# A change to a kernel

A Trainium2 kernel in raw Bass. Each change is traced through the code before it is run; then its result is given, and at the end why.

## The inputs

From the reference program:

~~~python
kernel_name = 'mk_seq_postln_d2_jaxref_r8_f1b02a'
~~~

The reference program's inputs, by name, type and shape:

~~~text
L0_attn_x: float32 [4, 1024, 128]
L0_attn_mask: int32 [4, 256]
L0_attn_Wq: float32 [128, 128]
L0_attn_bq: float32 [128]
L0_attn_Wk: float32 [128, 128]
L0_attn_bk: float32 [128]
L0_attn_Wv: float32 [128, 128]
L0_attn_bv: float32 [128]
L0_attn_Wo: float32 [128, 128]
L0_attn_bo: float32 [128]
L0_ffn_Wq: float32 [128, 2560]
L0_ffn_Wkv: float32 [128, 5120]
L0_ffn_Ws: float32 [128, 40]
L0_ffn_Wd: float32 [128, 40]
L0_ffn_Wo: float32 [64, 640]
L1_attn_Wq: float32 [128, 128]
L1_attn_bq: float32 [128]
L1_attn_Wk: float32 [128, 128]
L1_attn_bk: float32 [128]
L1_attn_Wv: float32 [128, 128]
L1_attn_bv: float32 [128]
L1_attn_Wo: float32 [128, 128]
L1_attn_bo: float32 [128]
L1_ffn_w_r: float32 [128, 1]
L1_ffn_b_r: float32 [1]
L1_ffn_W1: float32 [128, 512]
L1_ffn_b1: float32 [512]
L1_ffn_W2: float32 [512, 128]
L1_ffn_b2: float32 [128]
~~~

## The kernel

This version passes the check below. Parts that the changes do not touch are left out, as marked.

~~~python
import concourse.bass as bass
from concourse import mybir
from contextlib import ExitStack, nullcontext
F32 = mybir.dt.float32
F32R = mybir.dt.float32r
BF16 = mybir.dt.bfloat16
I32 = mybir.dt.int32
ALU = mybir.AluOpType
ACT = mybir.ActivationFunctionType
AX = mybir.AxisListType
P = 128
B, T, D = 4, 1024, 128
NT = T // P
HALF = 512
LN_EPS = 1e-5
H = 16
HD = D // H
ONE = 1
class Steps:
    def __init__(self, eng, sem, base=0):
        self.eng, self.sem, self.base, self.n = eng, sem, base, 0
# ... lines 22 to 25 left out
    def settle(self):
        self.eng.wait_ge(self.sem, self.base + self.n)
# ... lines 28 to 34 left out
def layer_norm_parts(nc, st, y, out, stats, mv, rs, tmp):
    for half in range(2):
        for t in range(4 * half, 4 * half + 4):
            st.done(nc.vector.bn_stats(stats[:, t, :], y[:, t, :]))
        yield
# ... lines 40 to 43 left out
    yield
# ... lines 45 to 49 left out
    for _ in range(3):
# ... lines 51 to 53 left out
        yield
    for half in range(2):
# ... lines 56 to 58 left out
        yield
def layer_norm(nc, st, y, out, stats, mv, rs, tmp):
    st.settle()
    for _ in layer_norm_parts(nc, st, y, out, stats, mv, rs, tmp):
        pass
LN_PARTS = 8
LN_STEPS = 3 * NT + 3 + 9
class Signals:
# ... lines 67 to 69 left out
        def sem(name):
            self.handles.append(self.held.enter_context(self.nc.semaphore(tag + name)))
            return self.handles[-1]
        return sem
    def clear(self, eng):
        numbers = sorted(handle.num for handle in self.handles)
        first = 0
        for n in range(1, len(numbers) + 1):
            if n == len(numbers) or numbers[n] != numbers[n - 1] + 1:
                eng.sem_clear(range(numbers[first], numbers[n - 1] + 1))
                first = n
    def release(self):
        self.held.close()
class Programs:
    def sync(self, body):
        self.sync_body = body
    def gpsimd(self, body):
        self.gpsimd_body = body
    def scalar(self, body):
        self.scalar_body = body
    def tensor(self, body):
        self.tensor_body = body
    def vector(self, body):
        self.vector_body = body
# ... lines 94 to 103 stand in the diff
    pe.wait_ge(judged, 3)
    nc.tensor.matmul(row, good[:, 0:1], ident[:, :], start=True, stop=True).then_inc(judged, 1)
def raise_flag(nc, dve, judged, row, total, count, flag):
    dve.wait_ge(judged, 4)
    nc.vector.reduce_sum(total[0:1, 0:1], row, AX.X).then_inc(judged, 1)
    dve.wait_ge(judged, 5)
    nc.vector.tensor_scalar(flag, total[0:1, 0:1], float(count), None, ALU.is_lt).then_inc(judged, 1)
    dve.wait_ge(judged, 6)
class ExpertFront:
# ... lines 113 to 117 left out
    def __init__(self, nc, ctx, signals, I, tag):
        NH, E, NG = self.NH, self.E, self.NG
        self.nc, self.I, self.tag = nc, I, tag
        held = lambda name, shape: ctx.enter_context(nc.sbuf_tensor(tag + name, shape, F32))
        self.picked, self.xT = held("picked", [P, 2, NT, NH * E]), held("xT", [P, T])
        self.base = self.end = nc.sbuf_base
        sb, sem = self.place, signals.names(tag)
# ... lines 125 to 133 left out
        self.clear, self.x_high, self.x_low, self.steps = map(sem, ("clear", "x_high", "x_low", "steps"))
    def place(self, name, shape, dt=F32):
        tensor = self.nc.alloc_sbuf_tensor_at(self.tag + name, shape, dt, offset=self.end)
# ... lines 137 to 139 left out
        self.end += -(-size // 32) * 32
# ... lines 141 to 155 left out
    def zero_beats(self):
        self.nc.gpsimd.memset(self.beats[:, :, :, :], 0.0).then_inc(self.clear, 1)
# ... lines 158 to 207 left out
def linear_into(nc, x_dram, out, ps, ident, I, place, signals, front):
    ctx = ExitStack()
    with ctx:
        sb = lambda name, shape, dt=F32: ctx.enter_context(nc.sbuf_tensor("a_" + name, shape, dt))
        sem = signals.names("a_")
# ... lines 213 to 268 left out
        def _(sp):
            def load_x(b):
                sp.dma_start(xs[:, b * NT:(b + 1) * NT, :], x_dram[b].rearrange("(t p) c -> p t c", p=P)).then_inc(x_in[b], 16)
            load_x(0)
            sp.dma_start(ident[:, :], I["ident"]).then_inc(ident_in, 16)
            for dst, src in ((wq, "L0_attn_Wq"), (wk, "L0_attn_Wk")):
                sp.dma_start(dst[:, :], I[src]).then_inc(qk_in, 16)
            for dst, src in ((bq, "L0_attn_bq"), (bk, "L0_attn_bk")):
                sp.dma_start(dst[:, :], I[src].rearrange("(p o) -> p o", o=1)).then_inc(qk_in, 16)
            sp.dma_start(wv[:, :, :], I["L0_attn_Wv"]).then_inc(v_in, 16)
            sp.dma_start(bv[:, :], I["L0_attn_bv"]).then_inc(v_in, 16)
            for dst, src in ((heads, "heads"), (spread, "spread")):
                sp.dma_start(dst[:, :], I[src]).then_inc(sel_in, 16)
            sp.dma_start(sel[:, :, :], I["sel"]).then_inc(sel_in, 16)
            sp.dma_start(wo[:, :], I["L0_attn_Wo"]).then_inc(o_in, 16)
            sp.dma_start(bo_all[:, :], I["L0_attn_bo"].rearrange("(o n) -> o n", o=1).broadcast_to([P, D])).then_inc(o_in, 16)
            for b in range(1, B):
                load_x(b)
            front.load_gates(sp)
            for n in range(2):
                front.load_weights(sp, n, n)
# ... lines 290 to 332 left out
        def _(act):
            nc.scalar.preload_act_table(ACT.Exp)
            def piece(n, kind, b, half):
# ... lines 336 to 357 left out
                elif kind == "turn_share":
                    nc.scalar.copy(share_rows[:, cols], bank[0:H, :]).then_inc(used_act, 1)
# ... lines 360 to 382 left out
        def _(pe):
            def piece(n, kind, b, half):
# ... lines 385 to 463 left out
        def _(dve):
# ... lines 465 to 491 left out
            def shares(b):
# ... lines 493 to 496 left out
                nc.vector.tensor_scalar(den[:, :], bank_of(n)[:, 0:NT * H], 1e-6, None, ALU.add).then_inc(used_dve, 1)
# ... lines 498 to 537 left out
            for b in range(B):
                for j in range(NJ):
# ... lines 540 to 546 left out
                    if j == 3 and b:
                        for half in range(2):
                            add_residual(b - 1, half)
                        norm = moment_parts(b - 1)
# ... lines 551 to 555 left out
                    if j == 5 and b == B - 1:
                        front.split_low(dve, 0)
                        dve.wait_ge(*reads(index["gates", b, 1]))
                        dve.wait_ge(front.clear, 1)
# ... lines 560 to 577 left out
def switch_attention(nc, x, out, ps, ident, I, place, signals, past, front, lead, recips, with_max, tag):
# ... lines 579 to 586 left out
    with ctx:
        sb = lambda name, shape, dt=F32: ctx.enter_context(nc.sbuf_tensor(tag + name, shape, dt))
        sem = signals.names(tag)
# ... lines 590 to 618 left out
        w_in, w_low, clear, x_low, steps = front.w_in, front.w_low, front.clear, front.x_low, front.steps
# ... lines 620 to 631 left out
        turn_b, acc_b = ps[:, 2, :], ps[:, 3, :]
# ... lines 633 to 680 left out
        def _(sp):
            if not ready:
                front.load_gates(sp)
                for n in range(2):
                    front.load_weights(sp, n, n)
            for e in range(E):
                at = DH * (e % 2)
                sp.dma_start(wo[at:at + DH, e // 2, :], I["L0_ffn_Wo"][:, e * D:(e + 1) * D]).then_inc(wo_in, 16)
            front.load_weights(sp, 2, 2)
            def batch(b, first, last):
                for h in range(NH):
                    if not (last and h + 3 >= NH):
                        front.load_weights(sp, b * NH + h + 3, (h + 3) % NH)
            batches(sp, batch)
            if lead is not None:
                sp.wait_ge(proj_ps, U * B * NH)
                sp.wait_ge(tok_rdy, TOK0 + NT * B * NH)
                lead.load(sp)
                lead.lay_first(sp)
        @block.gpsimd
        def _(pool):
# ... lines 702 to 706 left out
            nc.gpsimd.memset(ones[:, :], 1.0).then_inc(clear, 1)
# ... lines 708 to 760 left out
        def _(act):
# ... lines 762 to 794 left out
            def copy_acc(n):
                act.wait_ge(pv_done, PV0 + NT * (n + 1))
                act.wait_ge(accT_ps, ACCT0 + n)
                nc.scalar.copy(acc[:, :], acc_b).then_inc(acc_sb, 1)
# ... lines 799 to 889 left out
        def _(pe):
# ... lines 891 to 932 left out
            def turn(n, j):
                for p in range(NT // 2):
                    last = nc.tensor.transpose(turn_b[:, p * P:(p + 1) * P], tok[:, n % 4, j, 2 * p:2 * p + 2, :].rearrange("p a d -> p (a d)"), ident[:, :])
                last.then_inc(turn_ps, 1)
# ... lines 937 to 1080 left out
            pe.wait_ge(clear, 2)
# ... lines 1082 to 1118 left out
        def _(dve):
# ... lines 1120 to 1139 left out
            def reciprocals(n):
                dve.wait_ge(sumT_ps, SUMT0 + n + 1)
                nc.vector.reciprocal(recips[:, bass.ds(n * NT, NT)].rearrange("p (j m) -> p j m", j=4), turn_b[:, 0:2 * P].rearrange("p (m j c) -> p j m c", m=2, j=4)[:, :, :, 0]).then_inc(recip_rdy, 1)
# ... lines 1143 to 1153 left out
            def normalize(n):
# ... lines 1155 to 1157 left out
                nc.vector.tensor_tensor(o[:, :, :].rearrange("p (j f) d -> p f j d", f=2), turn_b.rearrange("p (j f d) -> p f j d", j=4, f=2),
                                        recips[:, bass.ds(n * NT, NT)].rearrange("p (f j) -> p f j", f=2).unsqueeze(3).broadcast_to([P, 2, 4, DH]), ALU.mult).then_inc(o_rdy, 1)
# ... lines 1160 to 1204 left out
            def period(n, b, h, par, before, ahead, start, has_next, projecting, splitting, slots, norm_last, gates_next):
                if gates_next and h == 1:
                    waiting["gates"] = gate_parts(b + 1)
                if norm_last and h == 4:
                    waiting["norm"] = moment_parts(b - 1)
                for p in range(NT // 2):
# ... lines 1211 to 1229 left out
                    if gates_next and (2 <= h <= 5 or h == 1 and p == 3):
                        next(waiting["gates"], None)
                        if h < 5:
                            next(waiting["gates"], None)
                    if norm_last and h in (4, 5) and p % 2:
                        next(waiting["norm"])
# ... lines 1236 to 1241 left out
            dve.wait_ge(clear, 2)
# ... lines 1243 to 1262 left out
def rotary_attention(nc, x, out, ps, ident, I, place, signals, tag):
# ... lines 1264 to 1267 left out
    NP = H // 2
    Z_PIECES = [(kind, half) for half in range(2) for kind in ("turn_out", "project_out")]
    X_PIECES = ([("turn_x", 0), ("turn_x", 1)] + [(kind, half) for kinds in (("q", "q_sw"), ("k", "k_sw")) for half in range(2) for kind in kinds]
                + [("v", 0), ("v", 1)])
    NZ, NX = len(Z_PIECES), len(X_PIECES)
# ... lines 1273 to 1276 left out
    with ctx:
        sb = lambda name, shape, dt=F32: ctx.enter_context(nc.sbuf_tensor(tag + name, shape, dt))
        sem = signals.names(tag)
# ... lines 1280 to 1297 left out
        recips, ok, good, total = sb("recips", [P, B * H * NT]), sb("ok", [P, B * H * NT]), sb("good", [P, 1]), sb("total", [1, 1])
        judged = sem("judged")
# ... lines 1300 to 1302 left out
        w_in, swapped, clear, bias_ps, bias_sb = map(sem, ("w_in", "swapped", "clear", "bias_ps", "bias_sb"))
        x_in, filled, used, rope_steps = map(sem, ("x_in", "filled", "used", "rope_steps"))
# ... lines 1305 to 1308 left out
        acc_b = [ps[:, 4, :], ps[:, 5, :]]
# ... lines 1310 to 1316 left out
        def z_index(b, k):
            return NX + (NZ + NX) * b + k
# ... lines 1319 to 1337 left out
        def _(sp):
# ... lines 1339 to 1358 left out
            sp.wait_ge(clear, 4)
# ... lines 1360 to 1375 left out
        def _(pool):
            pool.sem_inc(vg_rdy, ONE)
            nc.gpsimd.memset(ones[:, :], 1.0).then_inc(clear, 1)
# ... lines 1379 to 1383 left out
            nc.gpsimd.memset(vg[:, :, :, :, :], 0.0).then_inc(clear, 1)
            nc.gpsimd.memset(qpad[:, :, :, :].bitcast(F32), 0.0).then_inc(clear, 1)
            pool.wait_ge(clear, 3)
            nc.gpsimd.memset(vg[:, :, :, :, HD:HD + 1], 1.0).then_inc(clear, 1)
            pool.wait_ge(bias_sb, 3)
            pool.wait_ge(clear, 4)
            def residual(b):
                pool.wait_ge(used, z_index(b, NZ))
                nc.gpsimd.tensor_tensor(xb[:, :, :], x[:, bass.ds(b * NT, NT), :], b_all[:, 1, :].unsqueeze(1).broadcast_to([P, NT, D]), ALU.add).then_inc(xb_rdy, 1)
            def batch(b, first, last):
                pool.wait_ge(used, z_index(b, 0))
# ... lines 1395 to 1403 left out
        def _(act):
            act.sem_inc(exp_rdy, ONE)
            nc.scalar.preload_act_table(ACT.Exp)
            with act.Fori(0, B * NP) as pair:
                for kt in range(NT):
                    step = pair * NT + kt
                    act.wait_ge(pv_done, ONE + VC - 1 + step)
                    for s in range(2):
                        act.wait_ge(score_ps, ONE + SC + 2 * step + s + 1)
                        nc.scalar.activation(probs[:, kt % 2, s, :], score_b[s], ACT.Exp, scale=float(HD) ** -0.5).then_inc(exp_rdy, 1)
        @block.tensor
        def _(pe):
# ... lines 1416 to 1418 left out
            pe.wait_ge(clear, 1)
# ... lines 1420 to 1423 left out
            for j in range(2):
                nc.tensor.matmul(ps[:, 1 + j, 0:D], ones[0:1, 0:P], rows[:, 2 + j, :], start=True, stop=True).then_inc(bias_ps, 1)
            pe.wait_ge(bias_sb, 3)
            def piece(index, kind, half, b):
# ... lines 1428 to 1437 left out
                if kind == "turn_out" and half == 0:
                    pe.wait_ge(ao_rdy, ONE + 2 * NP * (b + 1))
# ... lines 1440 to 1470 left out
            def scores(b, i, first, pieces_before):
# ... lines 1472 to 1476 left out
                if with_max and kt == 0:
                    pe.wait_ge(exp_rdy, ONE + 2 * step)
                    pe.wait_ge(used, z_index(b, 0) + pieces_before)
# ... lines 1480 to 1490 left out
            def products(b, i):
                par, pp, kt, pair = i // STEPS % 2, i // NT % (G // 2), i % NT, i // NT
                pe.wait_ge(exp_rdy, ONE + 2 * (b * BS + i) + 2)
                if kt == 0:
                    pe.wait_ge(acc_sb, ONE + b * NP + max(pair - 1, 0 if isinstance(b, int) and b == 0 else -1))
# ... lines 1496 to 1501 left out
            def turn(b, pair):
                n = b * NP + pair
                pe.wait_ge(acc_sb, ONE + n + 1)
                pe.wait_ge(ao_rdy, ONE + 2 * n)
                for j in range(4):
                    last = nc.tensor.transpose(accT_b[:, j * P:(j + 1) * P], acc[:, pair % 2, j * P:(j + 1) * P], ident[:, :])
                last.then_inc(accT_ps, 1)
            for k, (kind, half) in enumerate(X_PIECES):
                piece(k, kind, half, 0)
            pe.wait_ge(used, NX)
            pe.sem_inc(filled, NZ)
# ... lines 1513 to 1530 left out
        def _(dve):
# ... lines 1532 to 1535 left out
            nc.vector.tensor_copy(b_col[:, :], ps[:, 0, 0:4]).then_inc(bias_sb, 1)
            for j in range(2):
                nc.vector.tensor_copy(b_all[:, j, :], ps[:, 1 + j, 0:D]).then_inc(bias_sb, 1)
            dve.wait_ge(bias_sb, 3)
            dve.wait_ge(w_in, W_IN)
            def piece(index, kind, half, b):
# ... lines 1542 to 1569 left out
            def norm(b):
                dve.wait_ge(used, z_index(b + 1, NZ) if not (isinstance(b, int) and b == B - 1) else z_index(B, NZ) - NX)
                st = Steps(dve, norm_steps, ONE + NORM_STEPS * b)
                layer_norm(nc, st, y, out[:, bass.ds(b * NT, NT), :], stats, mv, rs, tmp)
                st.settle_apart()
                assert st.n == NORM_STEPS, st.n
# ... lines 1576 to 1582 left out
            def copy_acc(b, pair):
                dve.wait_ge(pv_done, ONE + VC + NT * (b * NP + pair + 1))
                nc.vector.tensor_copy(acc[:, pair % 2, :], acc_b[pair % 2]).then_inc(acc_sb, 1)
# ... lines 1586 to 1598 left out
            dve.wait_ge(used, NX)
            dve.sem_inc(used, NZ)
            def batch(b, first, last):
                at = pieces(b, first, last)
                for i in range(BS):
# ... lines 1604 to 1611 left out
                    if i in at:
                        piece(*at[i])
                    if i == NORM_AT and not first:
                        norm(b - 1)
            batches(dve, batch)
            copy_acc(B - 1, NP - 1)
            normalize(B - 1, NP - 1)
            for k, (kind, half) in enumerate(Z_PIECES):
                piece(z_index(B, k) - NX, kind, half, B - 1)
            norm(B - 1)
class ExpertTail:
    PIECES = [("turn", half, c) for half in range(2) for c in range(3)]
    PIECES = PIECES[0:3] + [("project", 0, None)] + PIECES[3:6] + [("project", 1, None)]
# ... lines 1625 to 1630 left out
    def multiply(self, pe, k, bank):
        nc, (kind, half, c) = self.nc, self.PIECES[k]
        if kind == "turn":
# ... lines 1634 to 1638 left out
        else:
            for j in range(4):
                for c, n_rows in enumerate(self.rows):
                    last = nc.tensor.matmul(bank[:, j * P:(j + 1) * P], self.zT[0:n_rows, c, j * P:(j + 1) * P], self.wo[0:n_rows, c, :], start=(c == 0), stop=(c == 2))
        return last
    def take(self, dve, k, bank):
        nc, (kind, half, c) = self.nc, self.PIECES[k]
        if kind == "turn":
# ... lines 1647 to 1652 left out
    def norm(self, dve):
        st = Steps(dve, self.norm_steps)
        layer_norm(self.nc, st, self.y, self.out[:, (B - 1) * NT:B * NT, :], *self.norm_tiles)
        st.settle()
class RotaryLead:
    G = 4
    PIECES = ([("turn_x", 0), ("turn_x", 1)] + [(kind, half) for kinds in (("q", "q_sw"), ("k", "k_sw")) for half in range(2) for kind in kinds]
# ... lines 1660 to 1662 left out
    COUNTS = B * 8 * NT
    def __init__(self, nc, signals, x, ps, ident, I, tag):
        self.nc, self.x, self.I, self.ident, self.bank = nc, x, I, ident, ps[:, 0, :]
        self.base = self.end = nc.sbuf_base
        self.tag = tag
        sem, sb = signals.names(tag), self.place
# ... lines 1669 to 1674 stand in the diff
        self.split = sb("split", [P, 4, T], F32R)
        self.keys = sb("keys", [P, 2, T], F32R)
        self.queries = sb("queries", [P, 2, T], F32R)
        self.vg = [sb("vg0", [P, NT, self.G, 32])]
        self.v = sb("v", [P, B * NT, D])
        self.needs = self.end - 4 * (B - 1) * NT * D
# ... lines 1681 to 1683 left out
        self.needs_later = self.end
        self.heads = nc.dram_tensor(tag + "heads", [B, 2, H, 4, HD, T], F32).ap()
        self.q_in, self.k_in, self.v_in, self.clear = map(sem, ("q_in", "k_in", "v_in", "clear"))
        self.filled, self.used, self.rope_steps = map(sem, ("filled", "used", "rope_steps"))
        self.vg_rdy, self.laid_out, self.laid_first = map(sem, ("vg_rdy", "laid_out", "laid_first"))
        self.staged = [sem("staged0"), sem("staged1")]
    def place(self, name, shape, dt=F32):
        tensor = self.nc.alloc_sbuf_tensor_at(self.tag + name, shape, dt, offset=self.end)
# ... lines 1692 to 1694 left out
        self.end += -(-size // 32) * 32
# ... lines 1696 to 1698 left out
        I, b_col, b_all = self.I, self.b_col, self.b_all
# ... lines 1700 to 1717 left out
    def lay_out(self, sp, b, groups, laid, js=(0, 1)):
# ... lines 1719 to 1734 left out
        kind, half = self.PIECES[k]
# ... lines 1736 to 1740 left out
        if kind in ("q", "q_sw", "k", "k_sw"):
# ... lines 1742 to 1752 left out
        kind, half = self.PIECES[k]
# ... lines 1754 to 1762 left out
        elif kind in ("q", "k"):
# ... lines 1764 to 1774 left out
    def values(self, pool):
        nc, vg = self.nc, self.vg[0]
        pool.sem_inc(self.vg_rdy, ONE)
        nc.gpsimd.memset(vg[:, :, :, :], 0.0).then_inc(self.clear, 1)
        pool.wait_ge(self.clear, 1)
        nc.gpsimd.memset(vg[:, :, :, HD:HD + 1], 1.0).then_inc(self.clear, 1)
        pool.wait_ge(self.clear, 2)
# ... lines 1782 to 1784 left out
def rotary_led(nc, x, ps, ident, place, signals, lead, tail, ahead, recips, flag, tag):
# ... lines 1786 to 1789 left out
    NP = H // 2
    Z_PIECES = [(kind, half) for half in range(2) for kind in ("turn_out", "project_out")]
    X_PIECES = lead.PIECES
    NZ, NX, NE = len(Z_PIECES), len(X_PIECES), len(tail.PIECES)
    TURN = 3
    NORM_AT = 14
    NU = 3
# ... lines 1797 to 1799 left out
    with ctx:
        sb = lead.place
        sem = signals.names(tag)
# ... lines 1803 to 1811 left out
        ok, good, total = sb("ok", [P, lead.COUNTS + B * H * NT]), sb("good", [P, 1]), sb("total", [1, 1])
        lead.kept_from = lead.end
        out = sb("r3", [P, B * NT, D])
        judged = sem("judged")
        clear, filled, used, rope_steps = lead.clear, lead.filled, lead.used, lead.rope_steps
# ... lines 1817 to 1819 left out
        unit_b = [ps[:, 2 * k:2 * k + 2, :] for k in range(NU)]
        acc_b, piece_b = ps[:, 6, :], ps[:, 7, :]
# ... lines 1822 to 1825 left out
        def z_index(b, k):
            return NX + NE - NZ + (NZ + NX) * b + k
# ... lines 1828 to 1845 left out
        def _(sp):
            def stage(b, g):
                sp.wait_ge(score_ps, ONE + SC * (b * NG + g))
                lead.stage(sp, b, g)
            lead.lay_out(sp, 0, (1, NG), laid_out)
            def batch(b, first, last):
                sp.wait_ge(laid_out, ONE + 16 * 8 * (b + 1))
                if not first:
                    stage(b, 0)
                stage(b, 1)
                stage(b, 2)
                if not last:
                    lead.lay_out(sp, b + 1, (0, NG), laid_out, (0,))
                stage(b, 3)
                if not last:
                    lead.lay_out(sp, b + 1, (0, NG), laid_out, (1,))
            batches(sp, batch)
            ahead(sp)
        @block.gpsimd
        def _(pool):
            nc.gpsimd.memset(vg[1][:, :, :, :], 0.0).then_inc(clear, 1)
            pool.wait_ge(clear, 3)
            nc.gpsimd.memset(vg[1][:, :, :, HD:HD + 1], 1.0).then_inc(clear, 1)
            pool.wait_ge(clear, 4)
            def residual(b):
                pool.wait_ge(used, z_index(b, NZ))
                nc.gpsimd.tensor_tensor(xb[:, :, :], x[:, bass.ds(b * NT, NT), :], b_all[:, 1, :].unsqueeze(1).broadcast_to([P, NT, D]), ALU.add).then_inc(xb_rdy, 1)
            def batch(b, first, last):
                pool.wait_ge(used, NX if first else z_index(b, 0))
                for g in range(1 if first else 0, NG):
                    pool.wait_ge(pv_done, ONE + STEPS * (b * NG + g))
                    for hh in range(G):
                        at = (g * G + hh) * HD
                        nc.gpsimd.tensor_copy(vg[g % 2][:, :, hh, 0:HD], v[:, bass.ds(b * NT, NT), at:at + HD]).then_inc(vg_rdy, 1)
                    if g == 2:
                        residual(b)
            batches(pool, batch)
        @block.scalar
        def _(act):
            act.sem_inc(exp_rdy, ONE)
            for step in range(B * BS):
                act.wait_ge(pv_done, ONE + STEPS - 3 + step)
                for c in range(2):
                    u = 2 * step + c
                    act.wait_ge(score_ps, ONE + SC + u + 1)
                    nc.scalar.activation(probs[:, step % 4, c, :, :], unit_b[u % NU], ACT.Exp, scale=float(HD) ** -0.5).then_inc(exp_rdy, 1)
        @block.tensor
        def _(pe):
            pe.sem_inc(score_ps, ONE + SC)
            pe.sem_inc(pv_done, ONE + STEPS)
            def piece(index, kind, half, b, turned=0):
                bank = piece_b
                if turned:
                    pe.wait_ge(ao_rdy, ONE + 2 * turned)
                pe.wait_ge(used, index)
                c = half * HALF
                if kind == "turn_out" and half == 0:
                    pe.wait_ge(ao_rdy, ONE + 2 * NP * (b + 1))
                if kind in ("q", "q_sw", "k", "k_sw"):
                    w = {"q": wq, "q_sw": wq_sw, "k": wk, "k_sw": wk_sw}[kind]
                    last = nc.tensor.matmul(bank, w[:, :], xT[:, c:c + HALF], start=True, stop=True)
                if kind == "tail":
                    tail.multiply(pe, half, bank).then_inc(filled, 1)
                    return
                for j in range(4):
                    t, cols = 4 * half + j, bank[:, j * P:(j + 1) * P]
                    if kind == "turn_x":
                        last = nc.tensor.transpose(cols, x[:, b * NT + t, :], ident[:, :])
                    elif kind == "turn_out":
                        last = nc.tensor.transpose(cols, ao[:, t, :], ident[:, :])
                    elif kind == "v":
                        last = nc.tensor.matmul(cols, xT[:, t * P:(t + 1) * P], wv[:, :], start=True, stop=True)
                    elif kind == "project_out":
                        last = nc.tensor.matmul(cols, aoT[:, t * P:(t + 1) * P], wo[:, :], start=True, stop=True)
                last.then_inc(filled, 1)
            def score_unit(step, c):
# ... lines 1922 to 1930 left out
                for s in range(2):
                    at = 32 * (2 * pp + s)
                    last = nc.tensor.matmul(unit_b[u % NU][:, s, :], keys[at:at + 32, par, kt * P:(kt + 1) * P], queries[at:at + 32, par, c * HALF:(c + 1) * HALF], start=True, stop=True)
                last.then_inc(score_ps, 1)
            def products(b, i):
# ... lines 1936 to 1939 left out
                if kt == 0:
                    pe.wait_ge(acc_sb, ONE + b * NP + pair)
                for s in range(2):
                    for half in range(2):
                        at = 64 * s + 32 * half
                        last = nc.tensor.matmul(acc_b[at:at + 32, :], vg[par][:, kt, 2 * pp + s, :], probs[:, kt % 4, half, s, :],
                                                start=(kt == 0), stop=(kt == NT - 1))
                last.then_inc(pv_done, 1)
            def turn(b, pair, index):
                n = b * NP + pair
                pe.wait_ge(acc_sb, ONE + n + 1)
                pe.wait_ge(used, index)
                pe.wait_ge(ao_rdy, ONE + 2 * n)
                for j in range(4):
                    last = nc.tensor.transpose(piece_b[:, j * P:(j + 1) * P], acc[:, pair % 2, j * P:(j + 1) * P], ident[:, :])
                last.then_inc(accT_ps, 1)
            pe.wait_ge(used, NX)
            def batch(b, first, last):
                at = pieces(b, first, last)
                for i in range(BS):
# ... lines 1960 to 1966 left out
                    if i % NT == TURN and not (first and i == TURN):
                        turn(*((b, i // NT - 1) if i > TURN else (b - 1, NP - 1)), (NX if first else z_index(b, 0)) + sum(j < i for j in at))
                    if i in at:
                        piece(*at[i], turned_at(b, i))
            score_unit(0, 0)
# ... lines 1972 to 1981 stand in the diff
            dve.sem_inc(ao_rdy, ONE)
            dve.sem_inc(norm_steps, ONE)
            def piece(index, kind, half, b):
# ... lines 1985 to 2014 left out
            def norm(b):
                dve.wait_ge(used, z_index(b + 1, NZ) if not (isinstance(b, int) and b == B - 1) else z_index(B, NZ) - NX)
                st = Steps(dve, norm_steps, ONE + NORM_STEPS * b)
                layer_norm(nc, st, y, out[:, bass.ds(b * NT, NT), :], stats, mv, rs, tmp)
                st.settle_apart()
                assert st.n == NORM_STEPS, st.n
            def copy_acc(b, pair):
                dve.wait_ge(pv_done, ONE + STEPS + NT * (b * NP + pair + 1))
                nc.vector.tensor_copy(acc[:, pair % 2, :], acc_b).then_inc(acc_sb, 1)
            def normalize(b, pair):
                n = b * NP + pair
# ... lines 2026 to 2034 left out
            dve.wait_ge(used, NX)
            def batch(b, first, last):
                at = pieces(b, first, last)
                for i in range(BS):
                    before = (b, i // NT - 1) if i >= NT else (b - 1, NP - 1)
# ... lines 2040 to 2043 left out
                    if i in at:
                        piece(*at[i])
                    if i == NORM_AT and not first:
                        norm(b - 1)
                    if i == TAIL_NORM and first:
                        dve.wait_ge(used, NX + NE)
                        tail.norm(dve)
# ... lines 2051 to 2062 stand in the diff
        self.w1, self.w2 = sb("w1", [P, 4 * P]), sb("w2", [P, 4, D])
        self.b1, self.b2 = sb("b1", [P, 4]), sb("b2", [P, D])
        self.wr, self.br = sb("wr", [P, P]), sb("br", [P, 1])
        self.r_in, self.w1_in, self.w2_in, self.b2_in = map(sem, ("r_in", "w1_in", "w2_in", "b2_in"))
    def load(self, sp, I):
        sp.dma_start(self.wr[:, :], I["L1_ffn_w_r"]).then_inc(self.r_in, 16)
        sp.dma_start(self.br[:, :], I["L1_ffn_b_r"].rearrange("(o n) -> o n", o=1).broadcast_to([P, 1])).then_inc(self.r_in, 16)
        sp.dma_start(self.w1[:, :], I["L1_ffn_W1"]).then_inc(self.w1_in, 16)
# ... lines 2071 to 2077 stand in the diff
    ctx = ExitStack()
    with ctx:
# ... lines 2080 to 2085 stand in the diff
        hid = sb("hid", [P, NB, T])
        shifts, kept = sb("shifts", [P, NT, D]), sb("kept", [P, 2, NT, D])
        y, yo = sb("y", [P, 2, NT, D]), sb("yo", [P, 2, NT, D])
        stats, mv, rs, shift = sb("stats", [P, NT, 6]), sb("mv", [P, NT, 2]), sb("rs", [P, NT]), sb("shift", [P, NT])
        tmp = sb("tmp", [P, 2, NT])
        assert kept_from is None or nc.sbuf_base <= kept_from
        r_in, w1_in, w2_in, b2_in = weights.r_in, weights.w1_in, weights.w2_in, weights.b2_in
# ... lines 2093 to 2097 left out
        piece_b = [ps[:, 0, :], ps[:, 1, :]]
        hid_b = [ps[:, i:i + 2, :].rearrange("p a n -> p (a n)") for i in (2, 4)]
        blk_b = [ps[:, 6, :], ps[:, 7, :]]
        MOMENT_STEPS, NEWTON_STEPS = 2 * NT + 2, 14
        block = ctx.enter_context(place)
        @block.sync
        def _(sp):
            if kept_from is None:
                weights.load(sp, I)
            for b in range(B - 1):
                sp.wait_ge(normed, NT * (b + 1))
                sp.dma_start(out_dram[b].rearrange("(t p) c -> p t c", p=P), yo[:, b % 2, :, :]).then_inc(out_done[b], 16)
            last = out_dram[B - 1].rearrange("(t p) c -> p t c", p=P)
            sp.wait_ge(normed, NT * B - NT // 2)
            sp.dma_start(last[:, NT // 2:, :], yo[:, (B - 1) % 2, NT // 2:, :]).then_inc(out_done[B - 1], 16)
            sp.wait_ge(norm_steps, 10 + NT // 2)
            sp.dma_start(last[:, 0:NT // 2, :], yo[:, (B - 1) % 2, 0:NT // 2, :]).then_inc(out_done[B - 1], 16)
            for b in range(B - 1):
                sp.wait_ge(out_done[b], 16)
            sp.wait_ge(out_done[B - 1], 16 * 2)
        @block.gpsimd
        def _(pool):
            if past is not None:
                past.clear(pool)
# ... lines 2122 to 2150 left out
        def _(act):
# ... lines 2152 to 2192 left out
                    finish_norm(b - 1)
            act.wait_ge(norm_steps, 10)
            act.wait_ge(out_done[B - 3], 16)
# ... lines 2196 to 2202 stand in the diff
                        pe.wait_ge(col_sb, b)
                    if b and half == 1:
                        pe.wait_ge(row_sb, 2 * b)
# ... lines 2206 to 2219 left out
            def expand(b, n):
                if NB * b + n >= 2:
                    pe.wait_ge(hid_sb, NB * b + n - 1)
                if b == 0 and n == 0:
                    pe.wait_ge(w1_in, 16 * 2)
                for s in range(0, T, HALF):
                    last = nc.tensor.matmul(hid_b[n % 2][:, s:s + HALF], w1[:, n * P:(n + 1) * P], xT[:, b % 2, s:s + HALF], start=True, stop=True)
                last.then_inc(hid_ps, 1)
            def contract(b):
# ... lines 2229 to 2231 left out
                for half in range(2):
                    if b:
                        pe.wait_ge(y_rdy, NT * (b - 1) + NT // 2 * (half + 1))
                    for j in range(4):
                        t = 4 * half + j
                        for n in range(NB):
# ... lines 2238 to 2259 stand in the diff
                dve.wait_ge(col_sb, b + 1)
                dve.wait_ge(row_sb, 2 * b + 2)
                if b:
# ... lines 2263 to 2302 left out
            def last_norm(b):
# ... lines 2304 to 2309 left out
                    st.link(nc.vector.scalar_tensor_tensor(rs[:, :], half_step, 1.5, rs[:, :], ALU.add, ALU.mult))
                st.link(nc.vector.scalar_tensor_tensor(shift[:, :], mv[:, :, 0], -1.0, rs[:, :], ALU.mult, ALU.mult))
                assert st.n == 10, st.n
# ... lines 2313 to 2319 stand in the diff
                st = Steps(dve, moments, MOMENT_STEPS * b)
                for half in range(2):
                    gather(b, half)
# ... lines 2323 to 2332 stand in the diff
    held = ExitStack()
    with held:
# ... lines 2335 to 2341 stand in the diff
        block = held.enter_context(nc.Block())
# ... lines 2343 to 2348 stand in the diff
                meet(sp, 2)
                depth.sync_body(sp)
# ... lines 2351 to 2358 stand in the diff
                meet(pool, 2)
                depth.gpsimd_body(pool)
                meet(pool, 3)
# ... lines 2362 to 2367 stand in the diff
                meet(act, 2)
                depth.scalar_body(act)
                meet(act, 3)
# ... lines 2371 to 2376 stand in the diff
                meet(pe, 2)
                depth.tensor_body(pe)
                meet(pe, 3)
# ... lines 2380 to 2385 stand in the diff
                meet(dve, 2)
                depth.vector_body(dve)
                meet(dve, 3)
    with nc.Block() as block:
        @block.gpsimd
        def _(pool):
            signals.clear(pool)
    signals.release()
def program(nc, I, out_dram):
    ctx = ExitStack()
    with ctx:
        ps = ctx.enter_context(nc.psum_tensor("banks", [P, 8, HALF], F32))
        ident = ctx.enter_context(nc.sbuf_tensor("ident", [P, P], F32))
        flag = ctx.enter_context(nc.sbuf_tensor("flag", [1, 4], I32))
        r1 = ctx.enter_context(nc.sbuf_tensor("r1", [P, B * NT, D], F32))
        r2 = ctx.enter_context(nc.sbuf_tensor("r2", [P, B * NT, D], F32))
        linear, middle, depth = (Signals(nc) for _ in range(3))
        with ExitStack() as held:
# ... lines 2404 to 2440 stand in the diff
    row, col = np.arange(P)[:, None], np.arange(P)[None, :]
    same_head = row // HD == col // HD
# ... lines 2443 to 2449 left out
    spread = (np.arange(H)[:, None] == np.arange(D)[None, :] // HD).astype(np.float32)
# ... lines 2451 to 2458 left out
def value_columns(w):
    import numpy as np
    by_column = np.asarray(w).reshape(-1, H, HD).transpose(0, 2, 1)
# ... lines 2462 to 2495 left out
~~~

## The check

Each version is built for the chip and then run in the instruction-level simulator with its race detector on. The run must end, and the outputs must be finite and agree with the reference within bounds. A version can fail by a data race, a semaphore race, a deadlock, NaN or inf, wrong values, a read of memory that it has not written, or a refusal by the build. The simulator fills memory that was never written with NaN and refuses most reads of bytes that still belong to an earlier tile.

## Change 1, to the kernel above

~~~diff
--- before.py
+++ after.py
@@ -94,10 +94,12 @@
 SAFE_LOW, SAFE_HIGH = 1e-18, 1e18
 def only_if(eng, flag):
     return eng.If(eng.value_load(flag[0:1, 2:3], min_val=0, max_val=1))
-def count_safe(nc, dve, judged, recips, ok, good):
+def safe_parts(nc, dve, judged, recips, ok, good):
     nc.vector.tensor_scalar(ok, recips, SAFE_LOW, None, ALU.is_ge).then_inc(judged, 1)
+    yield
     dve.wait_ge(judged, 1)
     nc.vector.scalar_tensor_tensor(ok, recips, SAFE_HIGH, ok, ALU.is_le, ALU.mult).then_inc(judged, 1)
+    yield
     dve.wait_ge(judged, 2)
     nc.vector.reduce_sum(good[:, 0:1], ok, AX.X).then_inc(judged, 1)
 def turn_counts(nc, pe, judged, good, ident, row):
@@ -1669,6 +1671,7 @@
         self.wq, self.wk, self.wv, self.wo, self.wq_sw, self.wk_sw = (sb(n, [P, D]) for n in ("wq", "wk", "wv", "wo", "wq_sw", "wk_sw"))
         self.b_col = sb("b_col", [P, 4])
         self.b_all = sb("b_all", [P, 2, D])
+        self.spared = self.end - self.base
         self.cos, self.sin = sb("cos", [P, T]), sb("sin", [P, T])
         self.xT = sb("xT", [P, T])
         self.rot, self.part = sb("rot", [P, HALF]), sb("part", [P, HALF])
@@ -1972,10 +1975,16 @@
             batches(pe, batch)
             for back in (2, 1):
                 products(B - 1, BS - back)
-            turn(B - 1, NP - 1, z_index(B, 0) - NX)
-            turn_counts(nc, pe, judged, good, ident, unit_b[0][0:1, 0, 0:P])
-            for k, (kind, half) in enumerate(Z_PIECES):
-                piece(z_index(B, k) - NX, kind, half, B - 1, B * NP)
+            def left():
+                turn(B - 1, NP - 1, z_index(B, 0) - NX)
+                yield
+                for k, (kind, half) in enumerate(Z_PIECES):
+                    piece(z_index(B, k) - NX, kind, half, B - 1, B * NP)
+                    yield
+                turn_counts(nc, pe, judged, good, ident, acc_b[0:1, 0:P])
+                pe.wait_ge(used, z_index(B, NZ) - NX)
+                pe.wait_ge(judged, 5)
+            return left()
         @block.vector
         def _(dve):
             dve.sem_inc(acc_sb, ONE)
@@ -2051,12 +2060,15 @@
             batches(dve, batch)
             copy_acc(B - 1, NP - 1)
             normalize(B - 1, NP - 1)
-            count_safe(nc, dve, judged, recips[:, :], ok[:, :], good)
-            for k, (kind, half) in enumerate(Z_PIECES):
-                piece(z_index(B, k) - NX, kind, half, B - 1)
-                if k == 1:
-                    raise_flag(nc, dve, judged, unit_b[0][0:1, 0, 0:P], total, P * (lead.COUNTS + B * H * NT), flag[0:1, 2:3])
-            norm(B - 1)
+            def left():
+                counted = safe_parts(nc, dve, judged, recips[:, :], ok[:, :], good)
+                for k, (kind, half) in enumerate(Z_PIECES):
+                    next(counted, None)
+                    piece(z_index(B, k) - NX, kind, half, B - 1)
+                raise_flag(nc, dve, judged, acc_b[0:1, 0:P], total, P * (lead.COUNTS + B * H * NT), flag[0:1, 2:3])
+                yield
+                norm(B - 1)
+            return left()
     return out
 class DepthWeights:
     def __init__(self, sb, sem):
@@ -2071,7 +2083,7 @@
         sp.dma_start(self.b1[:, :], I["L1_ffn_b1"]).then_inc(self.w1_in, 16)
         sp.dma_start(self.b2[:, :], I["L1_ffn_b2"].rearrange("(o n) -> o n", o=1).broadcast_to([P, D])).then_inc(self.b2_in, 16)
         sp.dma_start(self.w2[:, :, :], I["L1_ffn_W2"].rearrange("(n p) c -> p n c", p=P)).then_inc(self.w2_in, 16)
-def depth_lead(nc, x, out_dram, ps, ident, I, place, signals, past, weights, kept_from, tag):
+def depth_lead(nc, x, out_dram, ps, ident, I, place, signals, past, weights, kept_from, spared, tag):
     FF = 512
     NB = FF // P
     K = T // 2
@@ -2080,6 +2092,8 @@
         sb = lambda name, shape, dt=F32: ctx.enter_context(nc.sbuf_tensor(tag + name, shape, dt))
         sem = signals.names(tag)
         w1, w2, b1, b2, wr, br = weights.w1, weights.w2, weights.b1, weights.b2, weights.wr, weights.br
+        if kept_from is not None:
+            sb("spared", [P, spared // 4])
         xT = sb("xT", [P, 2, T])
         w_row, w_col, ge = sb("w_row", [P, 2, T]), sb("w_col", [P, 2, NT]), sb("ge", [P, 2, T])
         count, sel, weight = sb("count", [P, NT]), sb("sel", [P, 2, NT]), sb("weight", [P, 2, NT])
@@ -2196,7 +2210,7 @@
             for t in range(NT // 2, NT):
                 nc.scalar.activation(yo[:, (B - 1) % 2, t, :], y[:, (B - 1) % 2, t, :], ACT.Identity, bias=shift[:, t:t + 1], scale=rs[:, t:t + 1]).then_inc(normed, 1)
         @block.tensor
-        def _(pe):
+        def _(pe, left=iter(())):
             def turn_x(b):
                 for half in range(2):
                     if b and half == 0:
@@ -2238,22 +2252,29 @@
                             last = nc.tensor.matmul(blk_b[half][:, j * P:(j + 1) * P], hid[:, n, t * P:(t + 1) * P], w2[:, n, :], start=(n == 0), stop=(n == NB - 1))
                     last.then_inc(blk_ps, 1)
             turn_x(0)
+            next(left, None)
             router_row(0)
+            next(left, None)
             router_column(0)
             for b in range(B):
                 expand(b, 0)
+                next(left, None)
                 if b + 1 < B:
                     turn_x(b + 1)
+                next(left, None)
                 expand(b, 1)
+                next(left, None)
                 if b + 1 < B:
                     router_row(b + 1)
                 expand(b, 2)
+                for _ in left:
+                    pass
                 expand(b, 3)
                 if b + 1 < B:
                     router_column(b + 1)
                 contract(b)
         @block.vector
-        def _(dve):
+        def _(dve, left=iter(())):
             def choose(b):
                 dve.wait_ge(col_ps, b + 1)
                 nc.vector.tensor_copy(w_col[:, b % 2, :], piece_b[0][:, 0:NT]).then_inc(col_sb, 1)
@@ -2313,7 +2334,10 @@
                 dve.wait_ge(out_done[b - 2], 16)
                 for t in range(NT // 2):
                     st.done(nc.vector.tensor_scalar(yo[:, b % 2, t, :], y[:, b % 2, t, :], mv[:, t, 0:1], rs[:, t:t + 1], ALU.subtract, ALU.mult))
+            next(left, None)
             choose(0)
+            for _ in left:
+                pass
             for b in range(B):
                 if b + 1 < B:
                     choose(b + 1)
@@ -2323,10 +2347,12 @@
                     moment_stats(b, st, half)
                 moment_guess(b, st)
             last_norm(B - 1)
-def redo_all(nc, r1, r2, out_dram, ps, ident, I, past, flag):
+def redo_all(nc, r1, r2, out_dram, ps, ident, I, pasts, flag):
     signals = Signals(nc)
     sem = signals.names("redo_")
-    met = sem("met")
+    met, cleared = sem("met"), sem("cleared")
+    for past in pasts:
+        past.release()
     expert, rotary, depth = Programs(), Programs(), Programs()
     with nc.sbuf_tensor("redo_recips", [P, RotaryLead.COUNTS], F32) as recips:
         switch_attention(nc, r1, r2, ps, ident, I, nullcontext(expert), signals, None, None, None, recips, True, "b_redo_")
@@ -2335,7 +2361,7 @@
         r3 = held.enter_context(nc.sbuf_tensor("redo_r3", [P, B * NT, D], F32))
         rotary_attention(nc, r2, r3, ps, ident, I, nullcontext(rotary), signals, "c_redo_")
         weights = DepthWeights(lambda name, shape: held.enter_context(nc.sbuf_tensor("d_redo_" + name, shape, F32)), sem)
-        depth_lead(nc, r3, out_dram, ps, ident, I, nullcontext(depth), signals, None, weights, None, "d_redo_")
+        depth_lead(nc, r3, out_dram, ps, ident, I, nullcontext(depth), signals, None, weights, None, 0, "d_redo_")
         def meet(eng, count):
             eng.drain().then_inc(met, 1)
             eng.wait_ge(met, 5 * count)
@@ -2343,6 +2369,7 @@
         @block.sync
         def _(sp):
             with only_if(sp, flag):
+                sp.wait_ge(cleared, 1)
                 expert.sync_body(sp)
                 meet(sp, 1)
                 rotary.sync_body(sp)
@@ -2351,8 +2378,11 @@
                 meet(sp, 3)
         @block.gpsimd
         def _(pool):
-            past.clear(pool)
+            for past in pasts:
+                past.clear(pool)
+            pool.drain().then_inc(cleared, 1)
             with only_if(pool, flag):
+                pool.wait_ge(cleared, 1)
                 expert.gpsimd_body(pool)
                 meet(pool, 1)
                 rotary.gpsimd_body(pool)
@@ -2362,6 +2392,7 @@
         @block.scalar
         def _(act):
             with only_if(act, flag):
+                act.wait_ge(cleared, 1)
                 expert.scalar_body(act)
                 meet(act, 1)
                 rotary.scalar_body(act)
@@ -2371,6 +2402,7 @@
         @block.tensor
         def _(pe):
             with only_if(pe, flag):
+                pe.wait_ge(cleared, 1)
                 expert.tensor_body(pe)
                 meet(pe, 1)
                 rotary.tensor_body(pe)
@@ -2380,6 +2412,7 @@
         @block.vector
         def _(dve):
             with only_if(dve, flag):
+                dve.wait_ge(cleared, 1)
                 expert.vector_body(dve)
                 meet(dve, 1)
                 rotary.vector_body(dve)
@@ -2404,37 +2437,38 @@
             recips = held.enter_context(nc.sbuf_tensor("recips", [P, RotaryLead.COUNTS + B * H * NT], F32))
             front = ExpertFront(nc, held, middle, I, "b_")
             linear_into(nc, I["L0_attn_x"], r1, ps, ident, I, nc.Block(), linear, front)
-            expert, rotary = Programs(), Programs()
+            expert, rotary, ending = Programs(), Programs(), Programs()
             lead = RotaryLead(nc, middle, r2, ps, ident, I, "c_")
             tail = switch_attention(nc, r1, r2, ps, ident, I, nullcontext(expert), middle, linear, front, lead, recips[:, 0:lead.COUNTS], False, "b_")
             r3 = rotary_led(nc, r2, ps, ident, nullcontext(rotary), middle, lead, tail, lambda sp: weights.load(sp, I), recips, flag, "c_")
             weights = DepthWeights(lambda name, shape: lead.place("d_" + name, shape), depth.names("d_"))
+            linear.release()
+            depth_lead(nc, r3, out_dram, ps, ident, I, nullcontext(ending), depth, None, weights, lead.kept_from, lead.spared, "d_")
             with nc.Block() as block:
                 @block.sync
                 def _(sp):
                     expert.sync_body(sp)
                     rotary.sync_body(sp)
+                    ending.sync_body(sp)
                 @block.gpsimd
                 def _(pool):
                     expert.gpsimd_body(pool)
                     rotary.gpsimd_body(pool)
+                    ending.gpsimd_body(pool)
                 @block.scalar
                 def _(act):
                     expert.scalar_body(act)
                     rotary.scalar_body(act)
+                    ending.scalar_body(act)
                 @block.tensor
                 def _(pe):
                     expert.tensor_body(pe)
-                    rotary.tensor_body(pe)
+                    ending.tensor_body(pe, rotary.tensor_body(pe))
                 @block.vector
                 def _(dve):
                     expert.vector_body(dve)
-                    rotary.vector_body(dve)
-            linear.release()
-            depth_lead(nc, r3, out_dram, ps, ident, I, nc.Block(), depth, middle, weights, lead.kept_from, "d_")
-            middle.release()
-        redo_all(nc, r1, r2, out_dram, ps, ident, I, depth, flag)
-        depth.release()
+                    ending.vector_body(dve, rotary.vector_body(dve))
+        redo_all(nc, r1, r2, out_dram, ps, ident, I, (middle, depth), flag)
 def constants():
     import numpy as np
     ident = np.eye(P, dtype=np.float32)
~~~

### Trace

1. The diff, in order.
 - `safe_parts`: `count_safe` becomes a generator; `judged`, `ok`, `good`.
 - `RotaryLead`: records `self.spared` after `b_all`.
 - Rotary PE tail: becomes generator `left()`; bank 7 (`piece_b`), bank 6 (`acc_b` row for the counts), `used`, `judged`.
 - Rotary DVE tail: becomes `left()`; four Z pieces, `raise_flag`, one `yield`, `norm(B - 1)`.
 - `depth_lead`: a `spared` tensor; PE and DVE bodies take `left` and call `next(left, None)` at places.
 - `redo_all`: releases both `pasts`, clears them, gates the bodies on `cleared`.
 - `program`: the ending's bodies follow the rotary bodies in one block; `linear.release()` and `depth_lead` move before that block.

2. `safe_parts`. The first `next(counted, None)` issues the `is_ge` (`judged` 1); the second waits 1 and issues the `scalar_tensor_tensor` (2); the third waits 2 and issues the `reduce_sum` (3); the fourth is exhausted and returns None. Then `turn_counts` waits 3 and raises 4, `raise_flag` waits 4, raises 5, waits 5, raises 6. All three counting instructions are issued by k = 2, so the numbering agrees with `pe.wait_ge(judged, 3)`.

3. SBUF overlap. Does depth write bytes that the leftover rotary work still uses? After the spared part, lead holds cos and sin 8 KiB, xT 4, rot and part 4, split 16, keys 8, queries 8, vg0 4, v 16: 68 KiB. Depth holds xT 8, w_row 8, ge 8, hid 16, shifts 4, kept 8, y 8, yo 8: 68 KiB, plus small tensors w_col 64, count 32, sel 64, weight 64, stats 192, mv 64, rs 32, shift 32, tmp 64, which is 608 bytes. The end therefore passes `v` by 608 bytes, holding the end of `yo` and the moment tensors. Those are printed as used in the normalisation code, after DVE has drained `left`. The spared part keeps `b_all` and the weights such as `wo`, which `project_out` reads. The printed early users (turn, router, expand) come after the last `products` on the PE queue. The pool body of depth is left out at 2122 to 2150, so its first write cannot be checked here.

4. PSUM. Depth's `turn_x(0)` and the router use `piece_b`, banks 0 and 1; the hidden layer uses 2 to 5; contract uses 6 and 7. Rotary scores use banks 0 to 5 through `unit_b`; its accumulator is bank 6 and its piece bank 7. Can `contract(0)` meet a DVE read of banks 6 or 7? `left()` on PE ends with `pe.wait_ge(used, z_index(B, NZ) - NX)` and `pe.wait_ge(judged, 5)`, and `for _ in left: pass` runs it to the end before `expand(0, 3)` and `contract(0)`. The count row on bank 6 comes after `turn`, which waits `acc_sb` for the last `copy_acc`. The Trainium skill's PSUM page calls two engines on one bank and quadrant an error; these waits keep them apart, provided execution gets that far.

5. The merged PE stream, by hand, with `left` trips numbered:
 - `turn_x(0)`: `if b and half == 0` is false for b = 0.
 - trip 1: `turn(B - 1, NP - 1, ...)`.
 - `router_row(0)`.
 - trip 2: piece k = 0.
 - `router_column(0)`.
 - loop b = 0: `expand(0, 0)`; trip 3: piece k = 1.
 - `if b + 1 < B: turn_x(1)`.
 - trip 4: piece k = 2; `expand(0, 1)`; trip 5: piece k = 3.
 - `router_row(1)`, `expand(0, 2)`, then the rest of `left`: `turn_counts` and the two waits.

6. The merged DVE stream. Rotary body: `copy_acc(B - 1, NP - 1)`, `normalize(B - 1, NP - 1)`, then `return left()`. Normalize needs PE's `turn`, which is trip 1 and precedes any need for it in depth, so that passes. Depth body: `next(left, None)`, then `choose(0)`, then the rest of `left`. How far does one `next` on DVE run? The generator is
 `for k, (kind, half) in enumerate(Z_PIECES):` with `next(counted, None)` and `piece(...)`, then `raise_flag(...)`, then `yield`.
 There is no `yield` inside the for loop. A single `next` therefore issues all four pieces and the whole `raise_flag`, including `dve.wait_ge(judged, 4)`. `choose(0)` comes only after that on the DVE queue.

7. Does PE reach `turn_counts` without anything from `choose(0)`? In `turn_x(b)`: `if b and half == 0:` followed by `pe.wait_ge(col_sb, b)`. For b = 1 this is `col_sb >= 1`. The increment is in `choose(b)`: `dve.wait_ge(col_ps, b + 1)`, then `nc.vector.tensor_copy(w_col[:, b % 2, :], ...).then_inc(col_sb, 1)`. For `choose(0)` this brings `col_sb` to 1.
 Could something else raise `col_sb`? DVE itself waits `col_sb, b + 1` directly after that copy, so the count is one per batch and starts at zero; another increment would void that wait. Nothing printed raises it elsewhere.

8. The chain is then closed:
 - PE sits in `turn_x(1)` at `col_sb >= 1`, with trips 4 and 5 and `turn_counts` behind it on the same in-order stream.
 - DVE sits before `choose(0)`. Pieces k = 0 and k = 1 can complete, since PE issued them in trips 2 and 3. Piece k = 2 needs the bank that PE fills in trip 4. Its wait is among the lines left out, but the printed `dve.wait_ge(judged, 4)` in `raise_flag` suffices: the fourth increment of `judged` is in `turn_counts`, which PE issues after `expand(0, 2)`, later than `turn_x(1)`.
 - So PE needs `choose(0)`, `choose(0)` needs `raise_flag` to pass, and `raise_flag` needs PE past `turn_x(1)`. No other engine issues either increment.

9. Is it possible that the second half of `turn_x(1)` only, not the first, is guarded? The first guard is `half == 0` and is met at once; the second, `row_sb, 2 * b`, is for half 1. Either way both come before trip 4. The cycle does not depend on timing.

10. Remaining places. Semaphores: depth may now take numbers freed by `linear.release()`, while linear's handles are cleared by the pool inside the same block. Expert's PE and DVE wait `clear >= 2`, which follows pool work; where the pool's clear of `past` stands is left out. In `redo_all`, `met` and `cleared` are allocated before the releases, so they do not share a number with the cleared ranges, and every body waits `cleared >= 1`. `turn_x(3)` reads r3 of the last batch after `col_sb >= 3`, and `choose(2)` follows the `norm(B - 1)` in DVE order.

11. Weighing. The SBUF and PSUM reuse looks guarded where it is printed, and the semaphore reuse shows no printed fault. The wait cycle of step 8 is certain on every schedule: PE at `pe.wait_ge(col_sb, 1)` and DVE inside `left()` before its only `yield`. The forecast is a hang at the start of the depth part, before any output is complete.

Verdict before the run: it deadlocks (chance of passing: 4 in 100).

### Result

The version deadlocked.

~~~text
DeadlockException: Deadlock detected!
simulate(): machine quiescent with 35 timeline(s) still parked — deadlock:
  core 0 I-16046: parked on SemWait { wait: SyncWait { sync_type: semaphore, id: 197, ant_name: Some("d_col_sb"), wait_mode: sem_ge_imm, wait_value: Some(1), wait_reg: None }, receive_overhead_ns: 29 }
  core 0 I-1741: parked on SemWait { wait: SyncWait { sync_type: semaphore, id: 208, ant_name: Some("d_normed"), wait_mode: sem_ge_imm, wait_value: Some(8), wait_reg: None }, receive_overhead_ns: 0 }
  core 0 I-19290: parked on SemWait { wait: SyncWait { sync_type: semaphore, id: 138, ant_name: Some("c_filled"), wait_mode: sem_ge_imm, wait_value: Some(71), wait_reg: None }, receive_overhead_ns: 7 }
[cut]
~~~

## Trying a fix

Step 8 found this cycle. PE is parked at `d_col_sb` 1; DVE at `c_filled` 71, likely piece k = 2, before `judged` 4. `d_normed` 8 is SP's output wait, and the message is cut. The repair must let DVE return for `choose(0)` before piece k = 2.

~~~diff
--- before.py
+++ after.py
@@ -2066,6 +2066,6 @@
                     next(counted, None)
                     piece(z_index(B, k) - NX, kind, half, B - 1)
+                    yield
                 raise_flag(nc, dve, judged, acc_b[0:1, 0:P], total, P * (lead.COUNTS + B * H * NT), flag[0:1, 2:3])
-                yield
                 norm(B - 1)
             return left()
~~~

DVE's single `next` now stops after piece k = 0, whose fill PE issues before `router_column(0)`. `choose(0)` can then raise `col_sb` to 1, PE passes `turn_x(1)`, and the later pieces and the counts find their partners in order. The new risk is `choose(0)` writing its tiles before pieces 1 to 3; they fall on lead bytes those pieces likely do not read. A hidden race in the overlapped SBUF bytes remains possible, but passing is more likely. Chance of passing: 76 in 100.

The patched version passed the check.

The pass confirms that a return to `choose(0)` after piece k = 0 ends the deadlock; the patched version was not run on a chip. It cures the fault and gives up none of the PE overlap; on DVE, pieces 1 to 3 now follow `choose(0)`. "The repair must let DVE return" is too strong: draining `left` on PE before `turn_x(1)` would break the cycle too. That those pieces do not read the tiles was a guess at left-out lines.

## Why change 1 failed

The rule comes from the code: when each of two engines is blocked at a wait that only work behind the other's wait can meet, neither wait ever ends. The Trainium skill's page on debugging hangs lists unsatisfiable semaphore waits as a cause. Before the change all rotary bodies ended before the separate depth block began, so no depth wait stood in front of rotary work. A chip would hang as well (not run).

The trace in hindsight. The forecast was right, by the right cause. Steps 6 to 8 decided it.

Step 9 is false if its "is met at once" is read as the wait: the `half == 0` wait is `col_sb` >= 1, and the message shows a wait for that value parked. Its conclusion stands. Recounts hold: 68 KiB on both sides, 608 bytes of small tensors, five trips before `turn_counts`.

Step 8 leaned on `judged`, since the `filled` wait is left out; the message likely stops DVE earlier, at piece 2. Steps 3 and 10 left the depth pool body and the clears open. The patched version keeps those parts, so the check met no fault there; nothing is settled about a chip.

To carry over. When two phases' instruction streams are interleaved through generators, list the order on each engine and check that no wait, of either phase, depends on work that itself stands, directly or through another engine, behind a step which the waiting engine issues only after that wait.
